# A change to a kernel

A Trainium2 kernel in Tile for eight cores. Each change is traced through the code before it is run; then its result is given, and at the end why.

## The inputs

From the reference program:

~~~python
kernel_name = 'mk_adj_resnorm_d4_adj_r2_63b20f'
~~~

The reference program's inputs, by name, type and shape, before any split over the cores:

~~~text
x: bfloat16 [64, 128, 128]
adj: bfloat16 [64, 128, 128]
L0_gnn_W: bfloat16 [128, 256]
L0_gnn_b: bfloat16 [128]
L1_gnn_W: bfloat16 [128, 128]
L1_gnn_a: bfloat16 [256]
L2_gnn_weight: bfloat16 [128, 128]
L2_gnn_bias: bfloat16 [128]
L3_gnn_W1: bfloat16 [256, 128]
L3_gnn_b1: bfloat16 [128]
L3_gnn_W2: bfloat16 [128, 128]
L3_gnn_b2: bfloat16 [128]
L3_gnn_gamma: bfloat16 [128]
L3_gnn_beta: bfloat16 [128]
~~~

## The kernel

This version passes the check below.

~~~python
from concourse import mybir, bass
from concourse.masks import make_identity
BF = mybir.dt.bfloat16
F32 = mybir.dt.float32
AF = mybir.ActivationFunctionType
ALU = mybir.AluOpType
X = mybir.AxisListType.X
NB = 8
PCH = frozenset(c for c in range(5, 64) if c % 2)
FB = 7
EPS = 1e-5
def input_shard_spec():
    s = ("core_a", "core_b", "hbm")
    return {"x": (s, None, None), "adj": (s, None, None)}
def kernel(tc, ins, outs):
    nc = tc.nc
    V, S, G, T = nc.vector, nc.scalar, nc.gpsimd, nc.tensor
    out = outs[0]
    from contextlib import ExitStack
    with ExitStack() as es:
        cp = es.enter_context(tc.tile_pool(name="const", bufs=1))
        wp = es.enter_context(tc.tile_pool(name="work", bufs=2))
        kp = es.enter_context(tc.tile_pool(name="keep", bufs=4))
        bp = es.enter_context(tc.tile_pool(name="mf", bufs=16))
        mp = es.enter_context(tc.tile_pool(name="mt", bufs=4))
        dp = es.enter_context(tc.tile_pool(name="dram", bufs=5, space=bass.MemoryType.DRAM))
        yp = es.enter_context(tc.tile_pool(name="yps", bufs=2, space=bass.MemoryType.PSUM))
        ap = es.enter_context(tc.tile_pool(name="aps", bufs=1, space=bass.MemoryType.PSUM))
        pp = es.enter_context(tc.tile_pool(name="pps", bufs=2, space=bass.MemoryType.PSUM))
        E = mybir.EngineType
        es.enter_context(tc.manual_schedule(engines={E.PE, E.Activation, E.DVE, E.Pool}))
        def psum(shape, dt=F32):
            return pp.tile(shape, dt, name="pre", tag="pre")
        S.preload_act_table_set("natural_log_exp_and_others")
        xs = cp.tile([128, NB, 128], BF, name="xs")
        adj = cp.tile([128, NB, 128], BF, name="adj")
        w0 = cp.tile([128, 256], BF, name="w0")
        b0r = cp.tile([1, 128], BF, name="b0r")
        w1 = cp.tile([128, 129], BF, name="w1")
        a_bc = cp.tile([128, 256], BF, name="a_bc")
        w2 = cp.tile([128, 128], BF, name="w2")
        b2l_bc = cp.tile([128, 128], BF, name="b2l_bc")
        w31 = cp.tile([128, 2, 128], BF, name="w31")
        w32 = cp.tile([128, 128], BF, name="w32")
        b31r = cp.tile([1, 128], BF, name="b31r")
        rows = cp.tile([128, 3, 128], BF, name="rows")
        cols = cp.tile([128, 2], BF, name="cols")
        D = nc.sync.dma_start
        def bc(ap, n):
            return ap.unsqueeze(0).broadcast_to([128, n])
        S.dma_start(out=w0[:], in_=ins["L0_gnn_W"][:, :])
        D(out=xs[:, 0:2, :], in_=ins["x"][0:2].rearrange("b n d -> n b d"))
        D(out=adj[:, 0:2, :], in_=ins["adj"][0:2].rearrange("b n d -> n b d"))
        D(out=b0r[:], in_=ins["L0_gnn_b"][:].unsqueeze(0))
        D(out=w1[:, 0:128], in_=ins["L1_gnn_W"][:, :])
        D(out=a_bc[:], in_=bc(ins["L1_gnn_a"][:], 256))
        D(out=w2[:], in_=ins["L2_gnn_weight"][:, :])
        D(out=b2l_bc[:], in_=bc(ins["L2_gnn_bias"][:], 128))
        D(out=xs[:, 2:NB, :], in_=ins["x"][2:NB].rearrange("b n d -> n b d"))
        D(out=adj[:, 2:NB, :], in_=ins["adj"][2:NB].rearrange("b n d -> n b d"))
        D(out=w31[:], in_=ins["L3_gnn_W1"][:, :].rearrange("(t h) k -> h t k", t=2))
        D(out=b31r[:], in_=ins["L3_gnn_b1"][:].unsqueeze(0))
        D(out=w32[:], in_=ins["L3_gnn_W2"][:, :])
        for k, nme in enumerate(["L3_gnn_b2", "L3_gnn_gamma", "L3_gnn_beta"]):
            D(out=rows[:, k, :], in_=bc(ins[nme][:], 128))
        with nc.allow_non_contiguous_dma(reason="bias columns"):
            D(out=cols[:, 0:1], in_=ins["L3_gnn_b1"][:].unsqueeze(1))
            D(out=cols[:, 1:2], in_=ins["L3_gnn_b2"][:].unsqueeze(1))
        ident = cp.tile([128, 128], BF, name="ident")
        make_identity(nc, ident[:])
        ones1 = cp.tile([1, 128], BF, name="ones1")
        V.memset(ones1[:], 1.0)
        onesd = cp.tile([128, 128], BF, name="onesd")
        V.memset(onesd[:], 1.0 / 128)
        sel = cp.tile([128, 128], BF, name="sel")
        V.memset(sel[:], 0.0)
        V.memset(sel[:, 63:64], 1.0 / 128)
        epsc = cp.tile([128, 1], F32, name="epsc")
        V.memset(epsc[:], EPS)
        wab = cp.tile([128, 256], BF, name="wab")
        warep = cp.tile([128, 2, 128], BF, name="warep")
        w2c = cp.tile([128, 128], BF, name="w2c")
        w2g = cp.tile([128, 128], BF, name="w2g")
        b2cg = cp.tile([128, 128], BF, name="b2cg")
        b2col = cp.tile([128, 1], F32, name="b2col")
        deg = cp.tile([128, NB], F32, name="deg")
        rdeg = cp.tile([128, NB], F32, name="rdeg")
        dis = cp.tile([128, NB], F32, name="dis")
        def setup_l0():
            p = psum([128, 2, 128], BF)
            T.transpose(p[:, 0, :], w0[:, 0:128], ident[:])
            T.transpose(p[:, 1, :], w0[:, 128:256], ident[:])
            S.copy(wab[:], p[:].rearrange("p a b -> p (a b)"))
        def setup_l1():
            tmpa = cp.tile([128, 2, 128], F32, name="tmpa")
            V.tensor_tensor(tmpa[:], w1[:, 0:128].unsqueeze(1).broadcast_to([128, 2, 128]),
                            a_bc[:].rearrange("p (t o) -> p t o", t=2), ALU.mult)
            wa = cp.tile([128, 2], F32, name="wa")
            V.reduce_sum(wa[:], tmpa[:], axis=X)
            V.tensor_copy(w1[:, 128:129], wa[:, 1:2])
            V.tensor_copy(warep[:], wa[:].unsqueeze(2).broadcast_to([128, 2, 128]))
        def setup_l3():
            mean2 = cp.tile([128, 2], F32, name="mean2")
            V.reduce_sum(mean2[:, 0:1], w32[:], axis=X)
            V.reduce_sum(mean2[:, 1:2], rows[:, 0, :], axis=X)
            V.tensor_scalar(mean2[:], mean2[:], 1.0 / 128, None, ALU.mult)
            V.tensor_scalar(w2c[:], w32[:], mean2[:, 0:1], None, ALU.subtract)
            V.scalar_tensor_tensor(w2g[:], w32[:], mean2[:, 0:1], rows[:, 1, :], ALU.subtract, ALU.mult)
            V.scalar_tensor_tensor(b2cg[:], rows[:, 0, :], mean2[:, 1:2], rows[:, 1, :], ALU.subtract, ALU.mult)
            V.tensor_scalar(b2col[:], cols[:, 1:2], mean2[:, 1:2], None, ALU.subtract)
        def setup_deg(sl):
            n = sl.stop - sl.start
            V.reduce_sum(deg[:, sl], adj[:, sl, :], axis=X)
            V.reciprocal(rdeg[:, sl], deg[:, sl])
        def setup_dis():
            d1 = cp.tile([128, NB], F32, name="d1")
            V.tensor_scalar(d1[:], deg[:], 1.0, None, ALU.add)
            z1 = cp.tile([128, NB], F32, name="z1")
            V.tensor_scalar(z1[:], d1[:], 0.0, None, ALU.is_equal)
            V.tensor_tensor(d1[:], d1[:], z1[:], ALU.add)
            S.activation(d1[:], d1[:], AF.Ln)
            S.activation(d1[:], d1[:], AF.Exp, scale=-0.5)
            V.tensor_scalar(z1[:], z1[:], -1.0, 1.0, ALU.mult, ALU.add)
            V.tensor_tensor(dis[:], d1[:], z1[:], ALU.mult)
        def ln_stats(r):
            st = wp.tile([128, 6], F32, name="st")
            V.bn_stats(st[:], r)
            mv = wp.tile([128, 2], F32, name="mv")
            V.bn_aggr(mv[:], st[:])
            return mv
        def ln_rstd(mv):
            rs = wp.tile([128, 1], F32, name="rs")
            S.activation(rs[:], mv[:, 1:2], AF.Ln, bias=epsc[:, 0:1])
            S.activation(rs[:], rs[:], AF.Exp, scale=-0.5)
            return rs
        def ln_apply(outap, r, mv, rs):
            V.tensor_scalar(outap, r, mv[:, 0:1], rs[:, 0:1], ALU.subtract, ALU.mult)
        st_ = {}
        def pair_ln_stats(r, mv):
            for j in range(2):
                st = wp.tile([128, 6], F32, name="st")
                V.bn_stats(st[:], r[:, j, :])
                V.bn_aggr(mv[:, j, :], st[:])
        def pair_rstd(mv):
            rs = wp.tile([128, 2], F32, name="rs2")
            S.activation(rs[:], mv[:, :, 1], AF.Ln, bias=epsc[:, 0:1])
            S.activation(rs[:], rs[:], AF.Exp, scale=-0.5)
            return rs
        def pair_apply(o, r, mv, rs):
            for j in range(2):
                V.tensor_scalar(o[:, j, :], r[:, j, :], mv[:, j, 0:1], rs[:, j:j + 1], ALU.subtract, ALU.mult)
        def wt(shape, name, dt=BF, tag=None):
            return wp.tile(shape, dt, name=name, tag=tag or name)
        def kt(shape, name, dt=BF):
            return kp.tile(shape, dt, name=name)
        def prelude(pr):
            b0 = 2 * pr
            bs = (b0, b0 + 1)
            x = xs[:, b0:b0 + 2, :]
            p = psum([128, 2, 2, 128], BF)
            for j, b in enumerate(bs):
                T.transpose(p[:, j, 0, :], xs[:, b, :], ident[:])
                T.transpose(p[:, j, 1, :], adj[:, b, :], ident[:])
            yield "E"
            xaT = kt([128, 2, 2, 128], "xaT")
            S.copy(xaT[:], p[:])
            yield "P"
            p = psum([128, 2, 256])
            for j in range(2):
                T.matmul(p[:, j, :], xaT[:, j, 0, :], wab[:], start=True, stop=False)
                T.matmul(p[:, j, 0:128], ones1[:], b0r[:], start=False, stop=True)
            yield "E"
            pu = wt([128, 2, 256], "pu")
            S.copy(pu[:], p[:])
            yield "P"
            p = psum([128, 2, 128])
            for j, b in enumerate(bs):
                T.matmul(p[:, j, :], adj[:, b, :], pu[:, j, 128:256], start=True, stop=True)
            yield "E"
            t = wt([128, 2, 128], "t")
            for j, b in enumerate(bs):
                V.scalar_tensor_tensor(t[:, j, :], p[:, j, :], rdeg[:, b:b + 1], pu[:, j, 0:128], ALU.mult, ALU.add)
            r = wt([128, 2, 128], "r")
            V.scalar_tensor_tensor(r[:], t[:], 0.0, x, ALU.max, ALU.add)
            mv = wt([128, 2, 2], "mv2", F32)
            pair_ln_stats(r, mv)
            yield "E"
            rs = pair_rstd(mv)
            yield "E"
            x1 = wt([128, 2, 128], "x1")
            pair_apply(x1, r, mv, rs)
            yield "P"
            p = psum([128, 2, 128], BF)
            for j in range(2):
                T.transpose(p[:, j, :], x1[:, j, :], ident[:])
            yield "E"
            x1T = wt([128, 2, 128], "x1T", tag="xT")
            S.copy(x1T[:], p[:])
            yield "P"
            p = psum([128, 2, 2, 128])
            for j in range(2):
                T.matmul(p[:, j, 1, :], warep[:, 1, :], x1T[:, j, :], start=True, stop=True)
                T.matmul(p[:, j, 0, :], warep[:, 0, :], x1T[:, j, :], start=True, stop=True)
            ph = psum([128, 2, 129])
            for j in range(2):
                T.matmul(ph[:, j, :], x1T[:, j, :], w1[:], start=True, stop=True)
            yield "E"
            sm = wt([128, 2], "sm", F32)
            V.reduce_max(sm[:], p[:, :, 1, :], axis=X)
            s8 = wt([128, 2, 2], "s8", F32)
            V.tensor_scalar(s8[:, 0, :], sm[:], 0.8, None, ALU.mult)
            V.tensor_scalar(s8[:, 1, :], sm[:], -0.8, None, ALU.mult)
            pq = wt([128, 2, 2], "pq", F32)
            V.tensor_tensor(pq[:, 0, :], ph[:, :, 128], sm[:], ALU.subtract)
            V.tensor_scalar(pq[:, 1, :], pq[:, 0, :], 0.2, None, ALU.mult)
            hx = wt([128, 2, 129], "hx")
            G.memset(hx[:, :, 128:129], 1.0)
            S.copy(hx[:, :, 0:128], ph[:, :, 0:128])
            yield "E"
            AB = wt([128, 2, 2, 128], "AB")
            S.activation(pq[:], pq[:], AF.Exp)
            for j in range(2):
                S.activation(AB[:, j, 0, :], p[:, j, 0, :], AF.Exp, scale=0.8, bias=s8[:, 0, j:j + 1])
                S.activation(AB[:, j, 1, :], p[:, j, 0, :], AF.Exp, scale=-0.8, bias=s8[:, 1, j:j + 1])
            yield "P"
            p = psum([128, 2, 128])
            for j in range(2):
                T.matmul(p[:, j, :], xaT[:, j, 1, :], hx[:, j, 0:128], start=True, stop=True)
            yield "E"
            for j in range(2):
                for h in range(2):
                    V.tensor_scalar(AB[:, j, h, :], AB[:, j, h, :], 1.0, pq[:, h, j:j + 1], ALU.min, ALU.mult)
            ET = wt([128, 2, 128], "ET")
            V.tensor_tensor(ET[:], AB[:, :, 0, :], AB[:, :, 1, :], ALU.max)
            aw = wt([128, 2, 128], "aw")
            S.copy(aw[:], p[:])
            yield "P"
            p = psum([128, 2, 129])
            for j in range(2):
                T.matmul(p[:, j, :], ET[:, j, :], hx[:, j, :], start=True, stop=True)
            yield "E"
            rd = wt([128, 2], "rd", F32)
            V.reciprocal(rd[:], p[:, :, 128])
            o = wt([128, 2, 128], "o", tag="t")
            for j in range(2):
                V.scalar_tensor_tensor(o[:, j, :], p[:, j, 0:128], rd[:, j:j + 1], aw[:, j, :], ALU.mult, ALU.add)
            r1 = wt([128, 2, 128], "r1")
            V.scalar_tensor_tensor(r1[:], o[:], 0.2, o[:], ALU.mult, ALU.max)
            r = wt([128, 2, 128], "r")
            V.tensor_tensor(r[:], r1[:], x1[:], ALU.add)
            mv = wt([128, 2, 2], "mv2", F32)
            pair_ln_stats(r, mv)
            yield "E"
            rs = pair_rstd(mv)
            yield "E"
            x2 = wt([128, 2, 128], "x2")
            pair_apply(x2, r, mv, rs)
            yield "P"
            p = psum([128, 2, 128], BF)
            for j in range(2):
                T.transpose(p[:, j, :], x2[:, j, :], ident[:])
            xb = wt([128, 2, 128], "xb")
            G.tensor_tensor(xb[:], x2[:], b2l_bc[:].unsqueeze(1).broadcast_to([128, 2, 128]), ALU.add)
            yield "E"
            x2T = wt([128, 2, 128], "x2T", tag="xT")
            S.copy(x2T[:], p[:])
            yield "P"
            p = psum([128, 2, 128])
            for j in range(2):
                T.matmul(p[:, j, :], x2T[:, j, :], w2[:], start=True, stop=True)
            yield "E"
            s = wt([128, 2, 128], "s", tag="ET")
            for j, b in enumerate(bs):
                S.activation(s[:, j, :], p[:, j, :], AF.Copy, scale=dis[:, b:b + 1])
            yield "P"
            p = psum([128, 2, 128])
            for j in range(2):
                T.matmul(p[:, j, :], xaT[:, j, 1, :], s[:, j, :], start=True, stop=False)
                T.matmul(p[:, j, :], ident[:], s[:, j, :], start=False, stop=True)
            yield "E"
            r = wt([128, 2, 128], "r")
            for j, b in enumerate(bs):
                V.scalar_tensor_tensor(r[:, j, :], p[:, j, :], dis[:, b:b + 1], xb[:, j, :], ALU.mult, ALU.add)
            mv = wt([128, 2, 2], "mv2", F32)
            pair_ln_stats(r, mv)
            yield "E"
            rs = pair_rstd(mv)
            yield "E"
            x3 = kt([128, 2, 128], "x3")
            pair_apply(x3, r, mv, rs)
            yield "P"
            p = psum([128, 2, 128], BF)
            for j in range(2):
                T.transpose(p[:, j, :], x3[:, j, :], ident[:])
            yield "E"
            x3T = wt([128, 2, 128], "x3T", tag="xT")
            S.copy(x3T[:], p[:])
            yield "P"
            p = psum([128, 2, 2, 128])
            T.matmul(p[:, 0, :, :], w31[:, 0, :], x3T[:], start=True, stop=True)
            T.matmul(p[:, 1, :, :], w31[:, 1, :], x3T[:], start=True, stop=True)
            if FB in bs:
                ph = psum([128, 2, 128])
                T.matmul(ph[:], x3T[:, FB - b0, :], w31[:], start=True, stop=False)
                T.matmul(ph[:, 0, :], ones1[:], b31r[:], start=False, stop=True)
            yield "E"
            hjT = kt([128, 2, 128], "hjT")
            V.tensor_copy(hjT[:], p[:, 1, :, :])
            up = kt([128, 2, 128, 2], "up")
            S.activation(up[:], p[:, 0, :, :].unsqueeze(3).broadcast_to([128, 2, 128, 2]), AF.Identity, bias=cols[:, 0:1])
            for j, b in enumerate(bs):
                st_[b] = dict(x3=x3[:, j, :], aT=xaT[:, j, 1, :], up=up[:, j, :, :], hjT=hjT[:, j, :])
            if FB in bs:
                uh = cp.tile([128, 2, 128], BF, name="uh")
                S.copy(uh[:], ph[:])
                ud = dp.tile([128, 128], BF, name="ud")
                D(out=ud[:], in_=uh[:, 0, :])
                nhj = cp.tile([128, 128], BF, name="nhj")
                G.tensor_scalar(nhj[:], uh[:, 1, :], -1.0, None, ALU.mult)
                st_[FB].update(ud=ud, hj=uh[:, 1, :], nhj=nhj)
        mfs = {}
        def mf_load(f):
            mf = bp.tile([128, 16, 128], BF, name="mf")
            q = f % 8
            D(out=mf[:], in_=st_[FB]["ud"][q * 16:(q + 1) * 16, :].unsqueeze(0).broadcast_to([128, 16, 128]))
            mfs[f] = mf
        def f_chunk(f):
            V.tensor_tensor(mfs[f][:], mfs[f][:], st_[FB]["nhj"][:].unsqueeze(1).broadcast_to([128, 16, 128]), ALU.max)
        mts, sqs = {}, {}
        def is_p(c):
            return c in PCH
        def p_chunk(c):
            d = st_[c // 8]
            q = c % 8
            mT = mp.tile([128, 16, 128], BF, name="mTp")
            G.tensor_tensor(
                mT[:], d["hjT"].unsqueeze(1).broadcast_to([128, 16, 128]),
                d["up"][:, q * 16:(q + 1) * 16, 0:1].broadcast_to([128, 16, 128]), ALU.add)
            mts[c] = mT
        def a_chunk(c):
            if not is_p(c):
                d = st_[c // 8]
                q = c % 8
                mts[c] = mp.tile([128, 16, 128], BF, name="mT")
                V.tensor_tensor(
                    mts[c][:].rearrange("p i (j t) -> p i j t", t=2),
                    d["hjT"].rearrange("p (j t) -> p j t", t=2).unsqueeze(1).broadcast_to([128, 16, 64, 2]),
                    d["up"][:, q * 16:(q + 1) * 16, :].unsqueeze(2).broadcast_to([128, 16, 64, 2]), ALU.add)
            mT = mts[c]
            V.tensor_scalar(mT[:], mT[:], 0.0, None, ALU.max)
            if c // 8 != FB:
                mf = bp.tile([128, 16, 128], BF, name="mf")
                nc.sync.dma_start_transpose(out=mf[:], in_=mT[:].rearrange("p i j -> p (i j)"))
                mfs[c] = mf
        def b_half(t):
            mT = mts[t // 2]
            hh = t % 2
            y = yp.tile([128, 8, 128], F32, name="y")
            for k in range(2):
                T.matmul(y[:, k * 4:(k + 1) * 4, :].rearrange("p a b -> p (a b)"), w2c[:],
                         mT[:, hh * 8 + k * 4:hh * 8 + (k + 1) * 4, :].rearrange("p a b -> p (a b)"), start=True, stop=True)
            return y
        def sq_half(t, y):
            sq = mp.tile([128, 8, 128], BF, name="sq")
            if t % 16 == 7:
                V.tensor_scalar(sq[:], y[:], b2col[:, 0:1], None, ALU.add)
                V.tensor_tensor(sq[:], sq[:], sq[:], ALU.mult)
            else:
                S.activation(sq[:], y[:], AF.Square, bias=b2col[:, 0:1])
            sqs[t] = sq
        vacc = ap.tile([128, 2, 256], F32, name="vacc")
        zacc = ap.tile([128, 2, 256], F32, name="zacc")
        def d_half(t):
            b, hc = divmod(t, 16)
            var = vacc[:, b % 2, 0:128]
            sq = sqs.pop(t)
            for k in range(8):
                i = hc * 8 + k
                o = i // 64 * 64
                T.matmul(var[:, o:o + 64], sq[:, k, :], sel[:, 63 - i + o:127 - i + o],
                         start=(hc == 0 and k == 0), stop=(hc == 15 and k == 7))
        def w_1(b):
            d = st_[b]
            ve = wp.tile([128, 128], F32, name="ve")
            V.tensor_scalar(ve[:], vacc[:, b % 2, 0:128], 0.0, None, ALU.max)
            d["ve"] = ve
        def w_2(b):
            d = st_[b]
            ve = d["ve"]
            S.activation(ve[:], ve[:], AF.Ln, bias=epsc[:, 0:1])
            S.activation(ve[:], ve[:], AF.Exp, scale=-0.5)
            w = kp.tile([128, 128], BF, name="w")
            G.tensor_tensor(w[:], ve[:], d["aT"], ALU.mult)
            d["w"] = w
        def g_chunk(b, q):
            d = st_[b]
            w, mf = d["w"], mfs.pop(b * 8 + q)
            z = zacc[:, b % 2, 0:128]
            if b == FB:
                T.matmul(z[:, q * 16:(q + 1) * 16], d["hj"], w[:, q * 16:(q + 1) * 16], start=True, stop=False)
            for k in range(16):
                i = q * 16 + k
                T.matmul(z[:, i:i + 1], mf[:, k, :], w[:, i:i + 1], start=(b != FB), stop=(b != FB or k == 15))
        xA = cp.tile([128, 6, 128], BF, name="xA")
        xB = cp.tile([128, 2, 128], BF, name="xB")
        evA = cp.tile([128, 8, 6, 128], BF, name="evA")
        evB = [cp.tile([128, 8, 128], BF, name=f"evB{k}") for k in range(2)]
        outv = out[:, :, :].rearrange("(r b) n d -> n r b d", b=NB)
        def send(k, cc):
            ev, src = ((evA[:], xA[:]), (evB[0][:], xB[:, 0, :]), (evB[1][:], xB[:, 1, :]))[k]
            pat = "R p b f -> S p R b f" if k == 0 else "R p f -> S p R f"
            cc.remote_dma_broadcast_einops(ev, src, remote_sem=cc.sems[k], repeat=pat)
            cc.wait_inc(cc.sems[k], 16, acquire=[ev])
            if k == 0:
                for b in range(6):
                    D(out=outv[:, :, b, :], in_=evA[:, :, b, :])
            else:
                D(out=outv[:, :, 5 + k, :], in_=ev)
        def final(b, cc):
            d = st_[b]
            zT = wp.tile([128, 128], BF, name="zT")
            S.copy(zT[:], zacc[:, b % 2, 0:128])
            yield "P"
            p = psum([128, 128])
            T.matmul(p[:], zT[:], w2g[:], start=True, stop=False)
            T.matmul(p[:], d["w"][:], b2cg[:], start=False, stop=False)
            T.matmul(p[:], d["aT"], rows[:, 2, :], start=False, stop=True)
            yield "E"
            r = wp.tile([128, 128], BF, name="rf")
            V.tensor_tensor(r[:], p[:], d["x3"], ALU.add)
            mv = ln_stats(r[:])
            yield "E"
            rs = ln_rstd(mv)
            yield "E"
            ln_apply(xA[:, b, :] if b < 6 else xB[:, b - 6, :], r[:], mv, rs)
            if b >= 6:
                send(b - 5, cc)
        class Runner:
            def __init__(self, gen, kind, at):
                self.gen, self.kind, self.at, self.steps = gen, kind, at, 0
            def step(self, kind, t):
                if self.kind != kind or t < self.at:
                    return
                self.steps += 1
                self.kind = next(self.gen, None)
                self.at = t + 2 if kind == "P" else (t if self.kind == "P" else t + 1)
        live = [Runner(prelude(0), "P", 0)]
        setup_l0()
        n = 0
        while live[0].kind is not None:
            for kind in "PE":
                for rn in live:
                    if rn.kind == kind and live[0].kind is not None:
                        rn.step(kind, 10 ** 6)
                        rn.at = 0
            if n == 0:
                setup_deg(slice(0, 2))
                setup_l1()
            if n == 3:
                setup_deg(slice(2, NB))
                setup_dis()
                live.append(Runner(prelude(1), "P", 0))
            if n == 8:
                setup_l3()
            n += 1
        live = live[1:]
        ftime = {}
        for q in range(8):
            ftime.setdefault(int(118 + q * 2), []).append(8 * FB + q)
        TC = 122
        for c in range(5):
            if is_p(c):
                p_chunk(c)
        a_chunk(0)
        a_chunk(1)
        ys = {0: b_half(0)}
        t = 0
        cc = None
        while t < 16 * NB + 20 or live:
            if t == TC:
                cc = es.enter_context(tc.collective(replica_groups=[list(range(8))],
                                                    shared_outs=[evA[:], evB[0][:], evB[1][:]], sems=3))
                send(0, cc)
            if t % 2 == 0 and t // 2 + 5 < 64 and is_p(t // 2 + 5):
                p_chunk(t // 2 + 5)
            if t % 2 == 0 and t // 2 + 2 < 64:
                a_chunk(t // 2 + 2)
            if t % 2 == 0 and FB * 8 <= t // 2 + 2 < 64:
                mf_load(t // 2 + 2)
            if t < 128:
                sq_half(t, ys.pop(t))
            for rn in live:
                rn.step("E", t)
            if t >= 20 and (t - 20) % 16 == 0 and (t - 20) // 16 < NB:
                w_1((t - 20) // 16)
            if t >= 21 and (t - 21) % 16 == 0 and (t - 21) // 16 < NB:
                w_2((t - 21) // 16)
            if t + 1 < 128:
                ys[t + 1] = b_half(t + 1)
            b, q = divmod(t - 24, 16)
            if 0 <= b < NB and q < 8:
                g_chunk(b, q)
            if 0 <= t - 3 < 128:
                d_half(t - 3)
            for f in ftime.get(t, ()):
                f_chunk(f)
            if t in (14, 46):
                live.append(Runner(prelude((t - 14) // 32 + 2), "P", t))
            if t >= 31 and (t - 31) % 16 == 0 and (t - 31) // 16 < NB:
                live.append(Runner(final((t - 31) // 16, cc), "E", t + 1))
            for rn in live:
                rn.step("P", t)
            live = [rn for rn in live if rn.kind is not None]
            t += 1
~~~

## The check

Each version is built for the chip and then run in the instruction-level simulator with its race detector on. The run must end, and the outputs must be finite and agree with the reference within bounds. A version can fail by a data race, a semaphore race, a deadlock, NaN or inf, wrong values, a read of memory that it has not written, or a refusal by the build. The simulator fills memory that was never written with NaN and refuses most reads of bytes that still belong to an earlier tile. Tile gives a tile its slot at its first write; tiles of one tag take their slots in the order in which the code first writes them, while other ready work may be reordered; a deadlock over slots is found when the kernel is built.

## Change 1, to the kernel above

~~~diff
--- before.py
+++ after.py
@@ -21,9 +21,10 @@
         cp = es.enter_context(tc.tile_pool(name="const", bufs=1))
         wp = es.enter_context(tc.tile_pool(name="work", bufs=2))
         kp = es.enter_context(tc.tile_pool(name="keep", bufs=4))
-        bp = es.enter_context(tc.tile_pool(name="mf", bufs=16))
+        bp = es.enter_context(tc.tile_pool(name="mf", bufs=18))
         mp = es.enter_context(tc.tile_pool(name="mt", bufs=4))
         dp = es.enter_context(tc.tile_pool(name="dram", bufs=5, space=bass.MemoryType.DRAM))
+        sp = es.enter_context(tc.tile_pool(name="sq", bufs=6))
         yp = es.enter_context(tc.tile_pool(name="yps", bufs=2, space=bass.MemoryType.PSUM))
         ap = es.enter_context(tc.tile_pool(name="aps", bufs=1, space=bass.MemoryType.PSUM))
         pp = es.enter_context(tc.tile_pool(name="pps", bufs=2, space=bass.MemoryType.PSUM))
@@ -72,9 +73,9 @@
         V.memset(ones1[:], 1.0)
         onesd = cp.tile([128, 128], BF, name="onesd")
         V.memset(onesd[:], 1.0 / 128)
-        sel = cp.tile([128, 128], BF, name="sel")
+        sel = cp.tile([128, 64], BF, name="sel")
         V.memset(sel[:], 0.0)
-        V.memset(sel[:, 63:64], 1.0 / 128)
+        V.memset(sel[:, 31:32], 1.0 / 128)
         epsc = cp.tile([128, 1], F32, name="epsc")
         V.memset(epsc[:], EPS)
         wab = cp.tile([128, 256], BF, name="wab")
@@ -196,7 +197,7 @@
             yield "E"
             x1T = wt([128, 2, 128], "x1T", tag="xT")
             S.copy(x1T[:], p[:])
-            yield "P"
+            yield "P2"
             p = psum([128, 2, 2, 128])
             for j in range(2):
                 T.matmul(p[:, j, 1, :], warep[:, 1, :], x1T[:, j, :], start=True, stop=True)
@@ -259,16 +260,16 @@
             p = psum([128, 2, 128], BF)
             for j in range(2):
                 T.transpose(p[:, j, :], x2[:, j, :], ident[:])
+            yield "E"
+            x2T = wt([128, 2, 128], "x2T", tag="xT")
+            S.copy(x2T[:], p[:])
+            yield "P"
+            p = psum([128, 2, 128])
+            for j in range(2):
+                T.matmul(p[:, j, :], x2T[:, j, :], w2[:], start=True, stop=True)
+            yield "E"
             xb = wt([128, 2, 128], "xb")
             G.tensor_tensor(xb[:], x2[:], b2l_bc[:].unsqueeze(1).broadcast_to([128, 2, 128]), ALU.add)
-            yield "E"
-            x2T = wt([128, 2, 128], "x2T", tag="xT")
-            S.copy(x2T[:], p[:])
-            yield "P"
-            p = psum([128, 2, 128])
-            for j in range(2):
-                T.matmul(p[:, j, :], x2T[:, j, :], w2[:], start=True, stop=True)
-            yield "E"
             s = wt([128, 2, 128], "s", tag="ET")
             for j, b in enumerate(bs):
                 S.activation(s[:, j, :], p[:, j, :], AF.Copy, scale=dis[:, b:b + 1])
@@ -295,7 +296,7 @@
             yield "E"
             x3T = wt([128, 2, 128], "x3T", tag="xT")
             S.copy(x3T[:], p[:])
-            yield "P"
+            yield "P2" if FB in bs else "P"
             p = psum([128, 2, 2, 128])
             T.matmul(p[:, 0, :, :], w31[:, 0, :], x3T[:], start=True, stop=True)
             T.matmul(p[:, 1, :, :], w31[:, 1, :], x3T[:], start=True, stop=True)
@@ -361,7 +362,7 @@
                          mT[:, hh * 8 + k * 4:hh * 8 + (k + 1) * 4, :].rearrange("p a b -> p (a b)"), start=True, stop=True)
             return y
         def sq_half(t, y):
-            sq = mp.tile([128, 8, 128], BF, name="sq")
+            sq = sp.tile([128, 8, 128], BF, name="sq")
             if t % 16 == 7:
                 V.tensor_scalar(sq[:], y[:], b2col[:, 0:1], None, ALU.add)
                 V.tensor_tensor(sq[:], sq[:], sq[:], ALU.mult)
@@ -376,8 +377,8 @@
             sq = sqs.pop(t)
             for k in range(8):
                 i = hc * 8 + k
-                o = i // 64 * 64
-                T.matmul(var[:, o:o + 64], sq[:, k, :], sel[:, 63 - i + o:127 - i + o],
+                o = i // 32 * 32
+                T.matmul(var[:, o:o + 32], sq[:, k, :], sel[:, 31 - i + o:63 - i + o],
                          start=(hc == 0 and k == 0), stop=(hc == 15 and k == 7))
         def w_1(b):
             d = st_[b]
@@ -392,15 +393,15 @@
             w = kp.tile([128, 128], BF, name="w")
             G.tensor_tensor(w[:], ve[:], d["aT"], ALU.mult)
             d["w"] = w
-        def g_chunk(b, q):
+        def g_half(b, h):
             d = st_[b]
-            w, mf = d["w"], mfs.pop(b * 8 + q)
+            w, mf = d["w"], mfs[b * 8 + h // 2]
             z = zacc[:, b % 2, 0:128]
             if b == FB:
-                T.matmul(z[:, q * 16:(q + 1) * 16], d["hj"], w[:, q * 16:(q + 1) * 16], start=True, stop=False)
-            for k in range(16):
-                i = q * 16 + k
-                T.matmul(z[:, i:i + 1], mf[:, k, :], w[:, i:i + 1], start=(b != FB), stop=(b != FB or k == 15))
+                T.matmul(z[:, h * 8:(h + 1) * 8], d["hj"], w[:, h * 8:(h + 1) * 8], start=True, stop=False)
+            for k in range(8):
+                i = h * 8 + k
+                T.matmul(z[:, i:i + 1], mf[:, h % 2 * 8 + k, :], w[:, i:i + 1], start=(b != FB), stop=(b != FB or k == 7))
         xA = cp.tile([128, 6, 128], BF, name="xA")
         xB = cp.tile([128, 2, 128], BF, name="xB")
         evA = cp.tile([128, 8, 6, 128], BF, name="evA")
@@ -436,22 +437,31 @@
             if b >= 6:
                 send(b - 5, cc)
         class Runner:
+            total = 0
             def __init__(self, gen, kind, at):
-                self.gen, self.kind, self.at, self.steps = gen, kind, at, 0
-            def step(self, kind, t):
-                if self.kind != kind or t < self.at:
+                self.gen, self.kind, self.at, self.held = gen, kind, at, 0
+            def step(self, kind, t, limit=2):
+                if self.kind is None or self.kind[0] != kind or t < self.at:
                     return
-                self.steps += 1
+                if kind == "P":
+                    need = 2 if self.kind == "P2" else 1
+                    if Runner.total + need > limit:
+                        return
+                    self.held = need
+                    Runner.total += need
                 self.kind = next(self.gen, None)
-                self.at = t + 2 if kind == "P" else (t if self.kind == "P" else t + 1)
+                if kind == "E" and self.kind != "E":
+                    Runner.total -= self.held
+                    self.held = 0
+                self.at = t + 2 if kind == "P" else (t if self.kind in ("P", "P2") else t + 1)
         live = [Runner(prelude(0), "P", 0)]
         setup_l0()
         n = 0
         while live[0].kind is not None:
             for kind in "PE":
                 for rn in live:
-                    if rn.kind == kind and live[0].kind is not None:
-                        rn.step(kind, 10 ** 6)
+                    if rn.kind and rn.kind[0] == kind and live[0].kind is not None:
+                        rn.step(kind, 10 ** 6, 99)
                         rn.at = 0
             if n == 0:
                 setup_deg(slice(0, 2))
@@ -497,17 +507,21 @@
                 w_2((t - 21) // 16)
             if t + 1 < 128:
                 ys[t + 1] = b_half(t + 1)
-            b, q = divmod(t - 24, 16)
-            if 0 <= b < NB and q < 8:
-                g_chunk(b, q)
+            b, h = divmod(t - 24, 16)
+            if 0 <= b < NB - 1:
+                g_half(b, h)
+            elif b == NB - 1 and h < 8:
+                g_half(b, 2 * h)
+                g_half(b, 2 * h + 1)
             if 0 <= t - 3 < 128:
                 d_half(t - 3)
             for f in ftime.get(t, ()):
                 f_chunk(f)
             if t in (14, 46):
                 live.append(Runner(prelude((t - 14) // 32 + 2), "P", t))
-            if t >= 31 and (t - 31) % 16 == 0 and (t - 31) // 16 < NB:
-                live.append(Runner(final((t - 31) // 16, cc), "E", t + 1))
+            b, h = divmod(t - 24, 16)
+            if h == (7 if b == NB - 1 else 15) and 0 <= b < NB:
+                live.append(Runner(final(b, cc), "E", t + 1))
             for rn in live:
                 rn.step("P", t)
             live = [rn for rn in live if rn.kind is not None]
~~~

### Trace

1. The hunks in order.
 - `mf` pool goes from 16 to 18 buffers, and a new `sq` pool of 6 replaces the `sq` tag of `mp` (4).
 - `sel` shrinks to 64 columns with the 1/128 column at 31; `d_half` uses blocks of 32 columns of `vacc`.
 - Two yields become `"P2"` (two `pre` PSUM tiles).
 - `xb` moves from the transpose stage to two E-stages later.
 - `g_chunk` (16 columns) becomes `g_half` (8 columns) over `mfs` and `zacc`, without `pop`.
 - `Runner` gains `total`, `held` and `limit`.
 - The main loop calls one `g_half` per t, and two per t for b=7; `final(b)` is appended at h=15 (h=7 for b=7).
 - `TC = 122` and `send(0, cc)` at t=122 are untouched.

2. Space. `mf` tiles are 4 KiB per partition, so the pool grows by 8 KiB to 72. `sq` is 6 × 2 KiB, up 4 KiB. `mT` and `mTp` take 32 KiB, `const` about 31 (`evA` 12, `evB` 4), `work` about 17, `keep` about 13. The sum is near 178 KiB against about 208 usable, which the Trainium skill's SBUF page gives. It fits with room.

3. Does the narrower `sel` still select column i? With o = i // 32 * 32, i=0 gives `sel[:, 31:63]`, so the nonzero column 31 sits at position 0. i=45 gives o=32, slice 18:50, position 13 = 45-32. i=127 gives o=96, slice 0:32, position 31. All slices lie inside 64 columns. Accumulation: only hc=0, k=0 has `start`, which by the Trainium skill's PSUM page clears the bits of the whole bank. The first write at columns 32, 64 and 96 then overwrites and later ones add. The other half of the bank belongs to batch b-1, complete at t=16b+2, before the start at t=16b+3. This closes.

4. `sq` slots: written at t, consumed by `d_half` at t+3, so four are alive and six exist. This closes.

5. `mf` slots. For chunk c the tile is written after `a_chunk(c)` at t=2c-4; its last `g_half(b, 2q+1)` falls at t=24+16b+2q+1 = 2c+25. Chunk c reuses the slot of c-18, last read at 2c-11, which precedes 2c-4. For b=7, tiles 56 to 63 load from t=108 and are read from t=136; `f_chunk` runs at t=118 to 132, before them. No slot cycle here.

6. `g_half` indices. h=13 gives `mfs[b*8+6]`, rows 8 to 15, columns 104 to 111, matching `i = h*8+k`. For b=7 the `hj` matmul starts 8 columns, then 8 single-column matmuls with `start=False` add to set bits. For other b each column is a complete group. `w_2(b)` at 21+16b precedes the first `g_half` at 24+16b. This closes.

7. Could the limit on `pre` stall a prelude past its deadline? In setup prelude(0) ends at n=18 and prelude(1) still owes its stages from the GCN aggregation's E onward. These run at t=0 to 6, before `p_chunk(17)` at t=24. Prelude(2) starts at 14; its first `P2` falls at t=24 with no other runner, and it ends at 45, before `p_chunk(33)` at 56. Prelude(3) starts at 46; its `P2` at t=56 goes before `final(1)` in `live`, so `final(1)` waits until 59. Its second `P2`, at t=75, finds `final(2)` holding one tile, so it goes at 76 and ends at 78. `p_chunk(49)` at 88 and `mf_load(56)` at 108 come later. `held` is released whenever the next kind is not E, including None. No negative count or starvation appears.

8. `xb` now is written in the E-stage that also writes `s`, two stages before its reader `V.scalar_tensor_tensor(r[:, j, :], ... xb[:, j, :] ...)`. `x2` has two buffers and no intervening writer takes its slot. SBUF operands on `G` are legal. This closes.

9. `zacc`: `final(b)` copies it in the E step at t=40+16b, before `g_half(b+1, 0)`'s successor work reaches the same half at 56+16b. For b=7, the last halves run at t=143 and the copy at 144. This closes.

10. Are `xA` rows ready when `send(0, cc)` runs? `send(0)` broadcasts `xA[:]`, all six batches. The write is `ln_apply(xA[:, b, :] ...)` in the last stage of `final(b)`. For b=4: appended at 24+64+15 = 103, E and P at 104, E at 106, 107, 108, written. For b=5: appended at 24+80+15 = 119, E at 120 (`zT`), P at 120, E at 122 (`r`, stats), 123 (`rstd`), 124 (`ln_apply`). Before the change it was appended at 31+80 = 111 and written at 116, six steps before 122.

11. At t=122 the send is the first statement of the loop body, ahead even of that t's `rn.step("E", t)`. It is therefore written in the program before the `ln_apply` of batch 5, two iterations later. Could a dependency put them right? Dependencies follow the order in which accesses are written: the earlier read has no earlier writer of `xA[:, 5, :]`, so only a write-after-read edge arises, which keeps the write behind the read. Nothing else writes that slice: `xA` is a single tile of the `const` pool and has no memset.

12. What arrives? `xA` keeps its slot from `final(0)`'s write, so columns of batch 5 are its own, never-written bytes, filled with NaN. The broadcast carries them into `evA`, and `D(out=outv[:, :, b, :], in_=evA[:, :, b, :])` for b=5 stores them to the output of all eight cores. Sends for b=6 and 7 follow their own `ln_apply` directly and are in order.

13. Weighing: the arithmetic, slots and PSUM counts close. The broadcast at the fixed `TC = 122` overtakes the last stage of `final(5)` at 124 on every schedule. The bytes are unwritten rather than another tile's, so the expected symptom is NaN in batch 5 of the output; an explicit refusal of the unwritten read is the second possibility.

Verdict before the run: it produces NaN or inf (chance of passing: 3 in 100).

### Result

The version read memory that it had not written, or went out of bounds.

~~~text
concourse.bass_interp.WorkerFailure: Worker process crashed during simulation: 1 (exit code 1), 2 (exit code 1), 3 (exit code 1), 5 (exit code 1), 6 (exit code 1), 7 (exit code 1)
Worker 1 raised RuntimeError: Attempt to read data for sbuf tensor xA_182 (id: 33) accessed memory that's partially uninitialized
(The other workers' errors are in this exception's `raised`, and on stderr.)
~~~

## Trying a fix

Steps 10 to 12 already found it: the message's `xA_182` is `xA`, and its uninitialized part is row block 5, sent at `TC = 122` before `final(5)` writes it at t=124. The repair here is to place `send(0, cc)` after that write; for the call at the top of the loop, t=125 is the earliest such iteration.

~~~diff
--- before.py
+++ after.py
@@ -478,5 +478,5 @@
         for q in range(8):
             ftime.setdefault(int(118 + q * 2), []).append(8 * FB + q)
-        TC = 122
+        TC = 125
         for c in range(5):
             if is_p(c):
~~~

At t=125 all six `ln_apply` writes to `xA` stand before the broadcast, so it waits for them. `final(6)` takes `cc` at t=135, after it is set; `final(5, cc)` gets None but never sends. The pre count is free at t=120, so `final(5)` is not delayed. No space changes. The remaining risk is a fault behind the aborted broadcast, in the last batches or the remote receipt, and it looks small. Chance of passing: 93 in 100.

The patched version passed the check.

The run confirms that the broadcast of `xA` needed to follow batch 5's write; the patched version was not run on a chip. The patch cures the fault by order in the code and keeps every hunk of the change. The call could also move below the `rn.step("E", t)` loop at t=124.

## Why change 1 failed

A dependency follows the order in which the accesses are written, so a read placed before a slice's first write does not wait for that write; only the write is held back. This comes from the order of the code. Before the change, batch 5 was written at t=116, and that lead of six iterations alone protected the send.

A chip's output would be wrong too: by the code's order, batch 5 would be sent from leftover bytes (not run). The refusal itself is a simulator rule, stated in the check.

The trace in hindsight. The cause was right, but the kind of failure was not. Steps 10 and 11 decided it, and both hold.

Step 12 is false in "The broadcast carries them into `evA`": the run stopped at the read of `xA`, so no NaN reached `evA` or the output. Step 13 inherits this in "the expected symptom is NaN in batch 5 of the output"; it ranked the refusal of the unwritten read second, and that came first.

Recounting gives the trace's numbers in steps 5, 7 and 9: 2c+25 for the last `g_half`, 59 and 76 for the delayed P steps, 143 and 144 for batch 7. The patched version keeps those lines and passes.

To carry over. When a change delays the producers of a buffer that is sent at a fixed loop count, recompute the last write's iteration for every slice against that count. An unwritten SBUF source of a `repeat=` broadcast stops this simulator at the read, before any NaN reaches an output.
